# A change to a kernel

A Trainium2 kernel in raw Bass. Each change is traced through the code before it is run; then its result is given, and at the end why.

## The inputs

From the reference program:

~~~python
kernel_name = 'mk_decoder_preln_d1_seqx_r8_b0f0e4'
~~~

The reference program's inputs, by name, type and shape:

~~~text
x: float32 [64, 64, 128]
ctx_1024: float32 [64, 64, 128]
L0_attn_Wv: float32 [128, 128]
L0_attn_bv: float32 [128]
L0_attn_Wo: float32 [128, 128]
L0_attn_bo: float32 [128]
L0_ffn_router_w: float32 [7, 128]
L0_ffn_routing_bias: float32 [7]
L0_ffn_sw1: float32 [352, 128]
L0_ffn_sw2: float32 [128, 352]
L0_ffn_sw3: float32 [352, 128]
L0_ffn_ew1: float32 [7, 352, 128]
L0_ffn_ew2: float32 [7, 128, 352]
L0_ffn_ew3: float32 [7, 352, 128]
~~~

## The kernel

This version passes the check below. Parts that the changes do not touch are left out, as marked.

~~~python
from contextlib import ExitStack
import concourse.bass as bass
from concourse import mybir
P = 128
D = 128
S = 64
B = 64
H = 16
DK = D // H
NB = P // S
U = B // NB
G = 2
HG = H // G
HP = H // 2
E = 7
NE = E + 1
I = 352
NTOK = B * S
CH = 3
LAST = I - (CH - 1) * P
SLOTS = (NTOK + E * (P - 1)) // P
ROW = 2 * D + 2
WT, TOK = 2 * D, 2 * D + 1
VW = 2 * NB * (DK + 1)
VALL = 384
NOWHERE = 1.0e6
EPS = 1e-5
KNEE = 8.0
Q_KNEE = 1.0 + 2.718281828459045 ** -KNEE
F32 = mybir.dt.float32
I32 = mybir.dt.int32
ALU = mybir.AluOpType
ACT = mybir.ActivationFunctionType
AX = mybir.AxisListType
def build(nc, x, ctxk, ctxv, wv, bv, wo, bo, rw, rb, wup, wdn, ident, hmask, tri, small, tokens, out):
    ctx = ExitStack()
    with ctx:
        def sb(name, shape, dt=F32):
            return ctx.enter_context(nc.sbuf_tensor(name, shape, dt))
        sems = {}
        def sem(name):
            if name not in sems:
                sems[name] = ctx.enter_context(nc.semaphore(name))
            return sems[name]
        early = sb("early", [P, 3 * U * D])
        x_all = early[:, 0:U * D].rearrange("p (u d) -> p u d", u=U)
# ... lines 47 to 49 left out
        h_all = sb("h_all", [P, U, D])
        hT_all = sb("hT_all", [P, U, D])
# ... lines 52 to 55 left out
        rw_sb = sb("rw_sb", [P, E])
        bv_sb = sb("bv_sb", [P, D])
        bo_sb = sb("bo_sb", [P, D])
        rb_sb = sb("rb_sb", [P, E])
        id_sb = sb("id_sb", [P, P])
# ... lines 61 to 73 left out
        xn = {k: sb(f"xn_{k}", [P, D]) for k in "psx"}
        xnT = sb("xnT", [P, D])
        pn = sb("pn", [P, D])
# ... lines 77 to 79 left out
        v_bd = {k: [sb(f"v_bd_{k}{i}", [P, VALL]) for i in range(2)] for k in "sx"}
# ... lines 81 to 84 left out
        on = {k: sb(f"on_{k}", [P, HP, 2, DK]) for k in "sx"}
        orow = sb("orow", [P, D])
        onT = sb("onT", [P, D])
        att = sb("att", [P, D])
        hT = sb("hT", [P, D])
        logits = sb("logits", [P, U, E])
        bank = [ctx.enter_context(nc.psum_tensor(f"bank{i}", [P, 512], F32)) for i in range(8)]
# ... lines 92 to 94 left out
        ps_qT, ps_oT, ps_wo = (bank[7][:, i * P:(i + 1) * P] for i in range(3))
        ps_hT = bank[4][:, 0:P]
        ps_r = bank[5][:, 0:E]
# ... lines 98 to 106 left out
        ps_up = [bank[2], bank[3]]
        ps_gT = [bank[4], bank[5]]
        ps_y = [bank[6][:, 0:D], bank[7][:, 0:D]]
        ps_fhT = [bank[6][:, D:2 * D], bank[7][:, D:2 * D]]
        rt = {n: sb(f"rt_{n}", [P, U, E]) for n in ("l", "cl", "q", "pr", "t", "ml", "key", "eq", "oh")}
        r1 = {n: sb(f"r1_{n}", [P, U]) for n in ("max", "win", "p", "tw", "rtw", "c1", "pos")}
        meta = sb("meta", [P, U, 2])
# ... lines 114 to 119 left out
        ps_tot = bank[1][:, 0:E * U]
        load = lambda eng, dst, src, name: eng.dma_start(dst, src).then_inc(sem(name), 16)
        def at(unit):
            return unit + 1
        def steps(eng, body, n, head, tail):
            for t in range(head):
                body(t, t % 2)
            with eng.Fori(0, (n - head - tail) // 2) as i:
                for k in range(2):
                    body(i * 2 + (head + k), (head + k) % 2)
            for t in range(n - tail, n):
                body(t, t % 2)
        DELAY = {"p": 0, "s": 1, "w": 2, "x": 3, "r": 4}
        A_STEPS, A_PEEL, A_LOOP_END = U + 4, 6, U
        def phase_a(eng, body):
            def one(t, par, fixed):
                u = {k: t - d for k, d in DELAY.items()}
                parity = {k: (par - d) % 2 for k, d in DELAY.items()}
                live = lambda k, off=0: not fixed or 0 <= u[k] + off < U
                body(u, parity, live)
            for t in range(A_PEEL):
                one(t, t % 2, True)
            with eng.Fori(0, (A_LOOP_END - A_PEEL) // 2) as i:
                for k in range(2):
                    one(i * 2 + (A_PEEL + k), k % 2, False)
            for t in range(A_LOOP_END, A_STEPS):
                one(t, t % 2, True)
        def wait_apart(eng, name, value):
            value = value if isinstance(value, int) else eng.snap(eng.to_reg(value))
            eng.wait_ge(sem("ready"), 1)
            eng.wait_ge(sem(name), value)
        def early_unit(u):
            return isinstance(u, int) and u < 2
        def first_unit(u):
            return isinstance(u, int) and u < 1
        block = ctx.enter_context(nc.Block())
        o_dram = nc.dram_tensor("attention_out", (U, NB, H, S, DK), F32, kind="Internal").ap()
        o_rows = o_dram.rearrange("u b h q d -> (u b h q d)").rearrange("(u p c) -> u p c", p=P, c=D)
        hs_dram = nc.dram_tensor("sorted_rows", (SLOTS * P, ROW), F32, kind="Internal").ap()
# ... lines 159 to 184 left out
            def body(u, par, live):
                if live("s"):
                    sp.wait_ge(sem("s_on"), at(u["s"]))
                    for b in range(NB):
                        load(sp, o_dram[u["s"], b, :, :, :].rearrange("h q d -> q h d"),
                             on["s"][S * b:S * (b + 1), :, :, :].rearrange("p a c d -> p (a c) d"), "s_out")
                    sp.wait_ge(sem("s_out"), 16 * NB * at(u["s"]))
                    if not first_unit(u["s"]):
                        sp.wait_ge(sem("s_oT"), at(u["s"]) - 1)
                    load(sp, orow[:], o_rows[u["s"], :, :], "w_rows")
# ... lines 195 to 203 left out
        N_SMALL = 16 * 11
        ones_in_v = lambda v, h2: v[S * h2:S * (h2 + 1), 0:HP * VW].rearrange(
            "p (a b c d) -> p a b c d", a=HP, b=NB, c=2)[:, :, :, h2, DK:DK + 1]
        def v_slots(v, h2):
            return v[S * h2:S * (h2 + 1), 0:HP * VW].rearrange(
                "p (a b c d) -> p a b c d", a=HP, b=NB, c=2)[:, :, :, h2, 0:DK]
        @block.gpsimd
        def _(pool):
# ... lines 212 to 221 left out
            for k in "sx":
                for i in range(2):
                    for h2 in range(2):
                        nc.gpsimd.memset(ones_in_v(v_bd[k][i], h2), 1.0).then_inc(sem("v_ones"), 1)
            pool.wait_ge(sem("v_ones"), 8)
            pool.wait_ge(sem("ready"), 1)
            pool.wait_ge(sem("l_small"), N_SMALL)
            pool.wait_ge(sem("l_ctx"), 32)
            def rstd(k, u):
                pool.wait_ge(sem(f"{k}_ve"), at(u))
                nc.gpsimd.tensor_tensor(rs[k][:], ve[k][:], mhalf[:], ALU.pow).then_inc(sem(f"{k}_rs"), 1)
            def by_head(k, par, src, u):
                if not early_unit(u):
                    pool.wait_ge(sem(f"{k}_sc"), at(u) * 2 - 4)
                nc.gpsimd.tensor_tensor(
                    k_hd[k][par][:], src.unsqueeze(2).broadcast_to([P, G, HG, S]),
                    hmask_sb[:, 0:HG].unsqueeze(1).unsqueeze(3).broadcast_to([P, G, HG, S]),
                    ALU.mult).then_inc(sem(f"{k}_khd"), 1)
            def body(u, par, live):
                if live("p"):
                    rstd("p", u["p"])
                if live("w"):
                    by_head("x", par["w"], ck_all[:, u["w"], :].rearrange("p (g k) -> p g k", g=G), u["w"])
                    if not early_unit(u["w"]):
                        wait_apart(pool, "x_pv", at(u["w"]) * 2 - 4)
                    nc.gpsimd.tensor_tensor(
                        v_bd["x"][par["w"]][:, 0:HP * VW].rearrange("p (a c d) -> p a c d", c=2, d=DK + 1)[:, :, :, 0:DK],
                        cv_all[:, u["w"], :].rearrange("p (a d) -> p a d", d=DK).unsqueeze(2).broadcast_to([P, HP * NB, 2, DK]),
                        hmask_sb[:, HG:HG + 2].unsqueeze(1).unsqueeze(3).broadcast_to([P, HP * NB, 2, DK]),
                        ALU.mult).then_inc(sem("x_v"), 1)
                if live("p"):
                    pool.wait_ge(sem("p_pT"), at(u["p"]))
                    by_head("s", par["p"], pT[:, :, :], u["p"])
                if live("w"):
                    rstd("s", u["w"])
                if live("x"):
                    rstd("x", u["x"])
            phase_a(pool, body)
            pool.wait_ge(sem("prefilled"), 16)
            def send(n, p):
                wait_apart(pool, "f_y", at(n))
                pool.indirect_dma_start(
                    out=hs_dram, out_offset=bass.IndirectOffsetOnAxis(ap=place[p][:, 0:1], axis=0),
                    in_=rowb[p][:, :], in_offset=None).then_inc(sem(f"b_sent{p}"), 16)
            steps(pool, send, U, 0, 0)
            def put(s, p):
                wait_apart(pool, "f_y", at(s + U))
                pool.indirect_dma_start(
                    out=out, out_offset=bass.IndirectOffsetOnAxis(ap=token[p][:, 0:1], axis=0),
                    in_=yrow[p][:, :], in_offset=None,
                    bounds_check=NTOK - 1, oob_is_err=False).then_inc(sem(f"c_put{p}"), 16)
# ... lines 273 to 276 left out
        def _(pe):
# ... lines 278 to 280 left out
            def scores(k, par, u, g):
                if g == 0:
                    pe.wait_ge(sem(f"{k}_khd"), at(u))
                    pe.wait_ge(sem(f"{k}_qbd"), at(u))
                if not first_unit(u):
                    pe.wait_ge(sem(f"{k}_prT{g}"), at(u) - 1)
                nc.tensor.matmul(ps_s[k][g][:, :], q_bd[k][par][:, g, :],
                                 k_hd[k][par][:, g, :, :].rearrange("p h k -> p (h k)"),
                                 start=True, stop=True).then_inc(sem(f"{k}_sc"), 1)
            def turn(k, u, g):
                pe.wait_ge(sem(f"{k}_exp{g}"), at(u))
                for i in range(4):
                    last = nc.tensor.transpose(ps_s[k][g][:, i * P:(i + 1) * P],
                                               pr[k][:, g, 2 * i:2 * i + 2, :].rearrange("p h k -> p (h k)"), id_sb[:])
                last.then_inc(sem(f"{k}_turn{g}"), 1)
            def weigh(k, par, u, g):
                pe.wait_ge(sem(f"{k}_prT{g}"), at(u))
                if g == 0:
                    pe.wait_ge(sem(f"{k}_v"), at(u))
                    if not first_unit(u):
                        pe.wait_ge(sem(f"{k}_on"), at(u) - 1)
                    if k == "s" and not (isinstance(u, int) and u < 3):
                        pe.wait_ge(sem("r_hTall"), at(u) - 3)
                    if k == "x" and not first_unit(u):
                        pe.wait_ge(sem("r_log"), at(u) - 1)
                for i in range(4):
                    at_col = (4 * g + i) * VW
                    last = nc.tensor.matmul(ps_o[k][:, at_col:at_col + P], prT[k][:, g, i, :],
                                            v_bd[k][par][:, at_col:at_col + P], start=True, stop=True)
                last.then_inc(sem(f"{k}_pv"), 1)
            def body(u, par, live):
                if live("s"):
                    scores("s", par["s"], u["s"], 0)
                    scores("s", par["s"], u["s"], 1)
                if live("x"):
                    pe.wait_ge(sem("s_xn"), at(u["x"]))
                    nc.tensor.transpose(ps_qT, xn["s"][:], id_sb[:]).then_inc(sem("s_qT"), 1)
                if live("p"):
                    pe.wait_ge(sem("p_xn"), at(u["p"]))
                    if not first_unit(u["p"]):
                        pe.wait_ge(sem("p_pT"), at(u["p"]) - 1)
                    nc.tensor.transpose(ps_xT, xn["p"][:], id_sb[:]).then_inc(sem("p_xT"), 1)
                if live("r"):
                    pe.wait_ge(sem("x_xn"), at(u["r"]))
                    pe.wait_ge(sem("s_on"), min(at(u["r"]) + 2, U) if isinstance(u["r"], int) else at(u["r"]) + 2)
                    nc.tensor.transpose(ps_hT, xn["x"][:], id_sb[:]).then_inc(sem("r_hT"), 1)
                if live("p"):
                    pe.wait_ge(sem("p_xnT"), at(u["p"]))
                    nc.tensor.matmul(ps_p, xnT[:], wv_sb[:], start=True, stop=True).then_inc(sem("p_p"), 1)
                if live("r"):
                    pe.wait_ge(sem("r_hTs"), at(u["r"]))
                    nc.tensor.matmul(ps_r, hT[:], rw_sb[:], start=True, stop=True).then_inc(sem("r_r"), 1)
                if live("w"):
                    pe.wait_ge(sem("w_rows"), at(u["w"]) * 16)
                    if not first_unit(u["w"]):
                        pe.wait_ge(sem("x_qbd"), at(u["w"]) - 1)
                    nc.tensor.transpose(ps_oT, orow[:], id_sb[:]).then_inc(sem("s_oT"), 1)
                if live("x"):
                    scores("x", par["x"], u["x"], 0)
                if live("w"):
                    pe.wait_ge(sem("s_onT"), at(u["w"]))
                    nc.tensor.matmul(ps_wo, onT[:], wo_sb[:], start=True, stop=True).then_inc(sem("s_wo"), 1)
                if live("x"):
                    scores("x", par["x"], u["x"], 1)
                if live("s"):
                    turn("s", u["s"], 0)
                if live("p"):
                    pe.wait_ge(sem("p_pn"), at(u["p"]))
                    nc.tensor.transpose(ps_pT, pn[:], id_sb[:]).then_inc(sem("p_T"), 1)
                if live("s"):
                    turn("s", u["s"], 1)
                    weigh("s", par["s"], u["s"], 0)
                    weigh("s", par["s"], u["s"], 1)
                if live("x"):
                    turn("x", u["x"], 0)
                    turn("x", u["x"], 1)
                if live("x"):
                    weigh("x", par["x"], u["x"], 0)
                    weigh("x", par["x"], u["x"], 1)
            phase_a(pe, body)
            pe.wait_ge(sem("chosen"), 1)
            by_et = rt["oh"][:].rearrange("p u e -> p e u")
            nc.tensor.matmul(ps_pre, tri_sb[:, 0, :], by_et, start=True, stop=True)
            nc.tensor.matmul(ps_tot, tri_sb[:, 1, :], by_et, start=True, stop=True).then_inc(sem("counted"), 1)
            pe.wait_ge(sem("placed"), 1)
            pe.wait_ge(sem("l_w"), 16 * (1 + CH))
            def up(n, p, expert):
                if not early_unit(n):
                    pe.wait_ge(sem("f_act"), at(n) - 2)
                    pe.wait_ge(sem("f_g"), at(n) - 2)
                pe.wait_ge(sem("f_hT"), at(n))
                nc.tensor.matmul(ps_gate[p][:, 0:I], fhT[p][:], wup_sb[:, expert, 0:I],
                                 start=True, stop=True).then_inc(sem("f_gate"), 1)
                nc.tensor.matmul(ps_up[p][:, 0:I], fhT[p][:], wup_sb[:, expert, I:2 * I],
                                 start=True, stop=True).then_inc(sem("f_up"), 1)
            def turn_g(n, p):
                pe.wait_ge(sem("f_g"), at(n))
                if not early_unit(n):
                    pe.wait_ge(sem("f_gT"), at(n) - 2)
                for c in range(CH):
                    w = P if c < CH - 1 else LAST
                    last = nc.tensor.transpose(ps_gT[p][0:w, c * P:(c + 1) * P], gate[p][:, c * P:c * P + w], id_sb[:])
                last.then_inc(sem("f_turn"), 1)
            def down(n, p, expert):
                pe.wait_ge(sem("f_gT"), at(n))
                if not early_unit(n):
                    pe.wait_ge(sem("f_y"), at(n) - 2)
                for c in range(CH):
                    w = P if c < CH - 1 else LAST
                    last = nc.tensor.matmul(ps_y[p], gT[p][0:w, c, :], wdn_sb[0:w, expert, c, :],
                                            start=(c == 0), stop=(c == CH - 1))
                last.then_inc(sem("f_down"), 1)
            def shared(n, p):
                if not (isinstance(n, int) and n + 1 >= U):
                    up(n + 1, 1 - p, E)
                if not first_unit(n):
                    down(n - 1, 1 - p, E)
                turn_g(n, p)
# ... lines 399 to 401 left out
            def expert_of(s):
                return pe.value_load(slot_expert[0:1, s:s + 1] if isinstance(s, int) else slot_expert[0:1, bass.ds(s, 1)],
                                     min_val=0, max_val=E - 1)
            def to_hT(s, p):
                pe.wait_ge(sem("c_fx"), at(s))
                pe.wait_ge(sem("f_y"), at(s + U) - (2 if early_unit(s) else 4))
                nc.tensor.transpose(ps_fhT[p], fx[p][:], id_sb[:]).then_inc(sem("c_hT"), 1)
            def routed(s, p):
                tail = isinstance(s, int)
                if not (tail and s + 2 >= SLOTS):
                    to_hT(s + 2, p)
                if not (tail and s + 1 >= SLOTS):
                    up(s + (U + 1), 1 - p, expert_of(s + 1))
                if not first_unit(s):
                    if not (tail and s + 1 >= SLOTS):
                        pe.wait_ge(sem("f_hT"), at(s + U) + 1)
                    down(s + (U - 1), 1 - p, expert_of(s - 1))
                turn_g(s + U, p)
            to_hT(0, 0)
            to_hT(1, 1)
            up(U, 0, expert_of(0))
            steps(pe, routed, SLOTS, 2, 2)
            down(U + SLOTS - 1, (SLOTS - 1) % 2, expert_of(SLOTS - 1))
        @block.scalar
        def _(act):
            act.wait_ge(sem("zeros"), 1)
            def block_diagonal(k, par, u, src, wait):
                act.wait_ge(sem(wait), at(u))
                if k == "s":
                    if not early_unit(u):
                        act.wait_ge(sem("s_sc"), at(u) * 2 - 4)
                elif not first_unit(u):
                    act.wait_ge(sem("x_sc"), at(u) * 2 - 2)
                for g in range(G):
                    for b in range(NB):
                        last = nc.scalar.copy(q_bd[k][par][S * b:S * (b + 1), g, S * b:S * (b + 1)],
                                              src[S * g:S * (g + 1), S * b:S * (b + 1)])
                last.then_inc(sem(f"{k}_qbd"), 1)
            def exp(k, u, g):
                act.wait_ge(sem(f"{k}_sub{g}"), at(u))
                nc.scalar.activation(pr[k][:, g, :, :], pr[k][:, g, :, :], ACT.Exp,
                                     scale=float(DK) ** -0.5).then_inc(sem(f"{k}_exp{g}"), 1)
            def turned(k, u, g):
                act.wait_ge(sem(f"{k}_turn{g}"), at(u))
                if not first_unit(u):
                    act.wait_ge(sem(f"{k}_pv"), 2 * at(u) - 3 + g)
                nc.scalar.copy(prT[k][:, g, :, :].rearrange("p i q -> p (i q)"), ps_s[k][g][:, :]).then_inc(sem(f"{k}_prT{g}"), 1)
            def body(u, par, live):
                if live("x"):
                    block_diagonal("x", par["x"], u["x"], ps_qT, "s_qT")
                if live("p"):
                    act.wait_ge(sem("p_xT"), at(u["p"]))
                    nc.scalar.copy(xnT[:], ps_xT).then_inc(sem("p_xnT"), 1)
                if live("r"):
                    act.wait_ge(sem("r_hT"), at(u["r"]))
                    nc.scalar.copy(hT[:], ps_hT).then_inc(sem("r_hTs"), 1)
                    nc.scalar.copy(hT_all[:, u["r"], :], ps_hT).then_inc(sem("r_hTall"), 1)
                if live("w"):
                    act.wait_ge(sem("s_oT"), at(u["w"]))
                    nc.scalar.copy(onT[:], ps_oT).then_inc(sem("s_onT"), 1)
                if live("s"):
                    exp("s", u["s"], 0)
                    exp("s", u["s"], 1)
                    turned("s", u["s"], 0)
                if live("p"):
                    block_diagonal("s", par["p"], u["p"], ps_pT, "p_T")
                    if not first_unit(u["p"]):
                        act.wait_ge(sem("s_khd"), at(u["p"]) - 1)
                    for g in range(G):
                        for b in range(NB):
                            last = nc.scalar.copy(pT[S * b:S * (b + 1), g, :], ps_pT[S * g:S * (g + 1), S * b:S * (b + 1)])
                    last.then_inc(sem("p_pT"), 1)
                    if not early_unit(u["p"]):
                        act.wait_ge(sem("s_pv"), at(u["p"]) * 2 - 4)
                    for b in range(NB):
                        for h2 in range(2):
                            src = pn[S * b:S * (b + 1), :].rearrange("p (a c d) -> p a c d", a=HP, c=2)[:, :, h2, :]
                            last = nc.scalar.copy(v_slots(v_bd["s"][par["p"]], h2)[:, :, b, :], src)
                    last.then_inc(sem("s_v"), 1)
                if live("s"):
                    turned("s", u["s"], 1)
                if live("x"):
                    exp("x", u["x"], 0)
                    exp("x", u["x"], 1)
                    turned("x", u["x"], 0)
                    turned("x", u["x"], 1)
            phase_a(act, body)
            act.wait_ge(sem("clipped"), 1)
            nc.scalar.activation(rt["q"][:], rt["cl"][:], ACT.Exp, scale=-1.0).then_inc(sem("exped"), 1)
            def silu(n, p):
                act.wait_ge(sem("f_gate"), at(n))
                if not early_unit(n):
                    act.wait_ge(sem("f_turn"), at(n) - 2)
                nc.scalar.activation(gate[p][:], ps_gate[p][:, 0:I], ACT.Silu).then_inc(sem("f_act"), 1)
            def gate_turned(n, p):
                act.wait_ge(sem("f_turn"), at(n))
                if not early_unit(n):
                    act.wait_ge(sem("f_down"), at(n) - 2)
                nc.scalar.copy(gT[p][:, 0:CH - 1, :].rearrange("p c q -> p (c q)"), ps_gT[p][:, 0:(CH - 1) * P])
                nc.scalar.copy(gT[p][0:LAST, CH - 1, :], ps_gT[p][0:LAST, (CH - 1) * P:CH * P]).then_inc(sem("f_gT"), 1)
            def shared(n, p):
                if not (isinstance(n, int) and n + 1 >= U):
                    copy_hT(n + 1, 1 - p)
                silu(n, p)
                gate_turned(n, p)
            def copy_hT(n, p):
                if not early_unit(n):
                    act.wait_ge(sem("f_up"), at(n) - 2)
                nc.scalar.copy(fhT[p][:], hT_all[:, n, :]).then_inc(sem("f_hT"), 1)
            act.wait_ge(sem("r_hTall"), U)
            copy_hT(0, 0)
            steps(act, shared, U, 3, 1)
            def routed_hT(s, p):
                act.wait_ge(sem("c_hT"), at(s))
                act.wait_ge(sem("f_up"), at(s + U) - 2)
                nc.scalar.copy(fhT[p][:], ps_fhT[p]).then_inc(sem("f_hT"), 1)
            def routed(s, p):
                silu(s + U, p)
                if not (isinstance(s, int) and s + 2 >= SLOTS):
                    routed_hT(s + 2, p)
                gate_turned(s + U, p)
            routed_hT(0, 0)
            routed_hT(1, 1)
            steps(act, routed, SLOTS, 2, 2)
        @block.vector
        def _(dve):
            done = [0]
            def link(ins):
                done[0] += 1
                ins.then_inc(sem("chain"), 1)
                dve.wait_ge(sem("chain"), done[0])
            def stats(k, src, u):
                nc.vector.bn_stats(st[k][:], src).then_inc(sem(f"{k}_st"), 1)
                wait_apart(dve, f"{k}_st", at(u))
                nc.vector.bn_aggr(mv[k][:], st[k][:]).then_inc(sem(f"{k}_mv"), 1)
                dve.wait_ge(sem(f"{k}_mv"), at(u))
                nc.vector.tensor_scalar(ve[k][:], mv[k][:, 1:2], EPS, None, ALU.add).then_inc(sem(f"{k}_ve"), 1)
            def normed(k, src, u):
                dve.wait_ge(sem(f"{k}_rs"), at(u))
                nc.vector.tensor_scalar(xn[k][:], src, mv[k][:, 0:1], rs[k][:, 0:1], ALU.subtract, ALU.mult).then_inc(sem(f"{k}_xn"), 1)
            def soften(k, u, g):
                dve.wait_ge(sem(f"{k}_sc"), 2 * at(u) - 1 + g)
                sc = ps_s[k][g][:, :].rearrange("p (h k) -> p h k", h=HG)
                nc.vector.tensor_reduce(mx[k][:, g, :], sc, AX.X, ALU.max).then_inc(sem(f"{k}_mx"), 1)
                dve.wait_ge(sem(f"{k}_mx"), 2 * at(u) - 1 + g)
                if not first_unit(u):
                    dve.wait_ge(sem(f"{k}_turn{g}"), at(u) - 1)
                nc.vector.tensor_tensor(pr[k][:, g, :, :], sc, mx[k][:, g, :].unsqueeze(2).broadcast_to([P, HG, S]),
                                        ALU.subtract).then_inc(sem(f"{k}_sub{g}"), 1)
            def normalise(k, u):
                dve.wait_ge(sem(f"{k}_pv"), 2 * at(u))
                o = [ps_o[k][S * b:S * (b + 1), 0:HP * VW].rearrange("p (a b c d) -> p a b c d", a=HP, b=NB, c=2)[:, :, b, :, :]
                     for b in range(NB)]
                for b in range(NB):
                    last = nc.vector.reciprocal(rden[k][S * b:S * (b + 1), :, :], o[b][:, :, :, DK])
                last.then_inc(sem(f"{k}_rden"), 1)
                dve.wait_ge(sem(f"{k}_rden"), at(u))
                if k == "s" and not first_unit(u):
                    dve.wait_ge(sem("s_out"), 16 * NB * (at(u) - 1))
                for b in range(NB):
                    rows = slice(S * b, S * (b + 1))
                    last = nc.vector.tensor_tensor(on[k][rows, :, :, :], o[b][:, :, :, 0:DK],
                                                   rden[k][rows, :, :].unsqueeze(3).broadcast_to([S, HP, 2, DK]), ALU.mult)
                last.then_inc(sem(f"{k}_on"), 1)
            def body(u, par, live):
                if live("p"):
                    xu = x_all[:, u["p"], :]
                    stats("p", xu, u["p"])
                if live("s"):
                    soften("s", u["s"], 0)
                if live("p"):
                    if not first_unit(u["p"]):
                        dve.wait_ge(sem("p_xT"), at(u["p"]) - 1)
                    normed("p", xu, u["p"])
                if live("s"):
                    soften("s", u["s"], 1)
                if live("p"):
                    dve.wait_ge(sem("p_p"), at(u["p"]))
                    if not first_unit(u["p"]):
                        dve.wait_ge(sem("p_T"), at(u["p"]) - 1)
                        dve.wait_ge(sem("s_v"), at(u["p"]) - 1)
                    nc.vector.tensor_tensor(pn[:], ps_p, bv_sb[:], ALU.add).then_inc(sem("p_pn"), 1)
                if live("x"):
                    soften("x", u["x"], 0)
                if live("w"):
                    xs = x_all[:, u["w"], :]
                    dve.wait_ge(sem("s_wo"), at(u["w"]))
                    nc.vector.tensor_tensor(att[:], ps_wo, bo_sb[:], ALU.add).then_inc(sem("s_att"), 1)
                    dve.wait_ge(sem("s_att"), at(u["w"]))
                    nc.vector.tensor_tensor(xs, xs, att[:], ALU.add).then_inc(sem("s_x"), 1)
                    wait_apart(dve, "s_x", at(u["w"]))
                    stats("s", xs, u["w"])
                if live("x"):
                    soften("x", u["x"], 1)
                if live("r"):
                    dve.wait_ge(sem("r_r"), at(u["r"]))
                    nc.vector.tensor_copy(logits[:, u["r"], :], ps_r).then_inc(sem("r_log"), 1)
                if live("s"):
                    normalise("s", u["s"])
                if live("x"):
                    normalise("x", u["x"])
                if live("w"):
                    normed("s", xs, u["w"])
                if live("x"):
                    xx = x_all[:, u["x"], :]
                    dve.wait_ge(sem("x_on"), at(u["x"]))
                    nc.vector.tensor_tensor(xx, xx, on["x"][:].rearrange("p a b d -> p (a b d)"), ALU.add).then_inc(sem("x_x"), 1)
                    wait_apart(dve, "x_x", at(u["x"]))
                    stats("x", xx, u["x"])
                    normed("x", xx, u["x"])
                    dve.wait_ge(sem("x_xn"), at(u["x"]))
                    nc.vector.tensor_copy(h_all[:, u["x"], :], xn["x"][:]).then_inc(sem("x_h"), 1)
            dve.wait_ge(sem("l_small"), N_SMALL)
            dve.wait_ge(sem("l_x0"), 16)
            dve.wait_ge(sem("l_x1"), 16)
# ... lines 617 to 620 left out
            link(nc.vector.tensor_tensor(rt["l"][:], logits[:], bcu(rb_sb[:, :]), ALU.add))
            nc.vector.tensor_scalar(rt["cl"][:], rt["l"][:], -50.0, 50.0, ALU.max, ALU.min).then_inc(sem("clipped"), 1)
            dve.wait_ge(sem("exped"), 1)
            link(nc.vector.tensor_scalar(rt["q"][:], rt["q"][:], 1.0, None, ALU.add))
# ... lines 625 to 665 left out
            def gated(n, p):
                dve.wait_ge(sem("f_act"), at(n))
                dve.wait_ge(sem("f_up"), at(n))
                nc.vector.tensor_tensor(gate[p][:], gate[p][:], ps_up[p][:, 0:I], ALU.mult).then_inc(sem("f_g"), 1)
            def shared_row(n, p, sent):
                if sent is not None:
                    dve.wait_ge(sem(f"b_sent{p}"), sent)
                nc.vector.tensor_copy(rowb[p][:, 0:D], h_all[:, n, :])
                nc.vector.tensor_copy(rowb[p][:, WT:ROW], meta[:, n, :])
                nc.vector.tensor_copy(place[p][:], r1["pos"][:, n:n + 1] if isinstance(n, int) else r1["pos"][:, bass.ds(n, 1)])
                dve.wait_ge(sem("f_down"), at(n))
                nc.vector.scalar_tensor_tensor(
                    rowb[p][:, D:2 * D], ps_y[p], r1["c1"][:, n:n + 1] if isinstance(n, int) else r1["c1"][:, bass.ds(n, 1)],
                    x_all[:, n, :], ALU.mult, ALU.add).then_inc(sem("f_y"), 1)
                dve.wait_ge(sem("f_y"), at(n))
            def b_step(n, p, sent):
                gated(n, p)
                if not first_unit(n):
                    shared_row(n - 1, 1 - p, sent)
            dve.wait_ge(sem("placed"), 1)
            PEEL = 4
            for n in range(PEEL):
                b_step(n, n % 2, 16 * ((n - 1) // 2) if n >= 3 else None)
            with dve.Fori(0, (U - PEEL) // 2) as i:
                for k in range(2):
                    b_step(i * 2 + (PEEL + k), k, i * 16 + 16 * ((PEEL + k - 1) // 2))
            shared_row(U - 1, (U - 1) % 2, 16 * ((U - 1) // 2))
            def routed_in(s, p, landed):
                dve.wait_ge(sem(f"c_row{p}"), landed)
                if not early_unit(s):
                    dve.wait_ge(sem("c_hT"), at(s) - 2)
                nc.vector.tensor_copy(fx[p][:], hs_all[:, s, 0:D]).then_inc(sem("c_fx"), 1)
            def routed_row(s, p, put):
                if put is not None:
                    dve.wait_ge(sem(f"c_put{p}"), put)
                nc.vector.tensor_copy(token[p][:], hs_all[:, s, TOK:ROW])
                dve.wait_ge(sem("f_down"), at(s + U))
                nc.vector.scalar_tensor_tensor(yrow[p][:], ps_y[p], hs_all[:, s, WT:WT + 1], hs_all[:, s, D:2 * D],
                                               ALU.mult, ALU.add).then_inc(sem("f_y"), 1)
                dve.wait_ge(sem("f_y"), at(s + U))
            def c_step(s, p, landed, put):
                gated(s + U, p)
                if landed is not None:
                    routed_in(s + 2, p, landed)
                if not first_unit(s):
                    routed_row(s - 1, 1 - p, put)
            routed_in(0, 0, 16)
            routed_in(1, 1, 16)
            for s in range(PEEL):
                c_step(s, s % 2, 16 * ((s + 2) // 2 + 1), 16 * ((s - 1) // 2) if s >= 3 else None)
            with dve.Fori(0, (SLOTS - 2 - PEEL) // 2) as i:
                for k in range(2):
                    c_step(i * 2 + (PEEL + k), k, i * 16 + 16 * ((PEEL + k + 2) // 2 + 1), i * 16 + 16 * ((PEEL + k - 1) // 2))
            for s in range(SLOTS - 2, SLOTS):
                c_step(s, s % 2, None, 16 * ((s - 1) // 2))
            routed_row(SLOTS - 1, (SLOTS - 1) % 2, 16 * ((SLOTS - 1) // 2))
def kernel(**inputs):
# ... lines 723 to 747 left out
    aps = [nc.dram_tensor(k, v.shape, mybir.dt.from_np(v.dtype), kind="ExternalInput").ap() for k, v in arrays.items()]
    out = nc.dram_tensor("out", (NTOK, D), F32, kind="ExternalOutput").ap()
# ... lines 750 to 753 left out
~~~

## The check

Each version is built for the chip and then run in the instruction-level simulator with its race detector on. The run must end, and the outputs must be finite and agree with the reference within bounds. A version can fail by a data race, a semaphore race, a deadlock, NaN or inf, wrong values, a read of memory that it has not written, or a refusal by the build. The simulator fills memory that was never written with NaN and refuses most reads of bytes that still belong to an earlier tile.

## Change 1, to the kernel above

~~~diff
--- before.py
+++ after.py
@@ -85,7 +85,6 @@
         on = {k: sb(f"on_{k}", [P, HP, 2, DK]) for k in "sx"}
         orow = sb("orow", [P, D])
         onT = sb("onT", [P, D])
-        att = sb("att", [P, D])
         hT = sb("hT", [P, D])
         logits = sb("logits", [P, U, E])
         bank = [ctx.enter_context(nc.psum_tensor(f"bank{i}", [P, 512], F32)) for i in range(8)]
@@ -107,7 +106,7 @@
         ps_up = [bank[2], bank[3]]
         ps_gT = [bank[4], bank[5]]
         ps_y = [bank[6][:, 0:D], bank[7][:, 0:D]]
-        ps_fhT = [bank[6][:, D:2 * D], bank[7][:, D:2 * D]]
+        ps_fhT = [bank[4][:, CH * P:], bank[5][:, CH * P:]]
         rt = {n: sb(f"rt_{n}", [P, U, E]) for n in ("l", "cl", "q", "pr", "t", "ml", "key", "eq", "oh")}
         r1 = {n: sb(f"r1_{n}", [P, U]) for n in ("max", "win", "p", "tw", "rtw", "c1", "pos")}
         meta = sb("meta", [P, U, 2])
@@ -129,8 +128,8 @@
                     body(i * 2 + (head + k), (head + k) % 2)
             for t in range(n - tail, n):
                 body(t, t % 2)
-        DELAY = {"p": 0, "s": 1, "w": 2, "x": 3, "r": 4}
-        A_STEPS, A_PEEL, A_LOOP_END = U + 4, 6, U
+        DELAY = {"n": 0, "p": 1, "s": 2, "w": 3, "x": 4, "r": 5}
+        A_STEPS, A_PEEL, A_LOOP_END = U + 5, 6, U
         def phase_a(eng, body):
             def one(t, par, fixed):
                 u = {k: t - d for k, d in DELAY.items()}
@@ -238,8 +237,8 @@
                     hmask_sb[:, 0:HG].unsqueeze(1).unsqueeze(3).broadcast_to([P, G, HG, S]),
                     ALU.mult).then_inc(sem(f"{k}_khd"), 1)
             def body(u, par, live):
-                if live("p"):
-                    rstd("p", u["p"])
+                if live("r"):
+                    rstd("x", u["r"])
                 if live("w"):
                     by_head("x", par["w"], ck_all[:, u["w"], :].rearrange("p (g k) -> p g k", g=G), u["w"])
                     if not early_unit(u["w"]):
@@ -249,13 +248,17 @@
                         cv_all[:, u["w"], :].rearrange("p (a d) -> p a d", d=DK).unsqueeze(2).broadcast_to([P, HP * NB, 2, DK]),
                         hmask_sb[:, HG:HG + 2].unsqueeze(1).unsqueeze(3).broadcast_to([P, HP * NB, 2, DK]),
                         ALU.mult).then_inc(sem("x_v"), 1)
+                    rstd("s", u["w"])
                 if live("p"):
                     pool.wait_ge(sem("p_pT"), at(u["p"]))
                     by_head("s", par["p"], pT[:, :, :], u["p"])
-                if live("w"):
-                    rstd("s", u["w"])
-                if live("x"):
-                    rstd("x", u["x"])
+                    pool.wait_ge(sem("p_xn"), at(u["p"]))
+                    nc.gpsimd.tensor_tensor(x_all[:, u["p"], :], x_all[:, u["p"], :], bo_sb[:], ALU.add).then_inc(sem("p_xb"), 1)
+                if live("r"):
+                    wait_apart(pool, "x_xn", at(u["r"]))
+                    nc.gpsimd.tensor_copy(h_all[:, u["r"], :], xn["x"][:]).then_inc(sem("x_h"), 1)
+                if live("n"):
+                    rstd("p", u["n"])
             phase_a(pool, body)
             pool.wait_ge(sem("prefilled"), 16)
             def send(n, p):
@@ -309,9 +312,6 @@
                                             v_bd[k][par][:, at_col:at_col + P], start=True, stop=True)
                 last.then_inc(sem(f"{k}_pv"), 1)
             def body(u, par, live):
-                if live("s"):
-                    scores("s", par["s"], u["s"], 0)
-                    scores("s", par["s"], u["s"], 1)
                 if live("x"):
                     pe.wait_ge(sem("s_xn"), at(u["x"]))
                     nc.tensor.transpose(ps_qT, xn["s"][:], id_sb[:]).then_inc(sem("s_qT"), 1)
@@ -320,41 +320,44 @@
                     if not first_unit(u["p"]):
                         pe.wait_ge(sem("p_pT"), at(u["p"]) - 1)
                     nc.tensor.transpose(ps_xT, xn["p"][:], id_sb[:]).then_inc(sem("p_xT"), 1)
-                if live("r"):
-                    pe.wait_ge(sem("x_xn"), at(u["r"]))
-                    pe.wait_ge(sem("s_on"), min(at(u["r"]) + 2, U) if isinstance(u["r"], int) else at(u["r"]) + 2)
-                    nc.tensor.transpose(ps_hT, xn["x"][:], id_sb[:]).then_inc(sem("r_hT"), 1)
+                if live("s"):
+                    scores("s", par["s"], u["s"], 0)
                 if live("p"):
                     pe.wait_ge(sem("p_xnT"), at(u["p"]))
                     nc.tensor.matmul(ps_p, xnT[:], wv_sb[:], start=True, stop=True).then_inc(sem("p_p"), 1)
-                if live("r"):
-                    pe.wait_ge(sem("r_hTs"), at(u["r"]))
-                    nc.tensor.matmul(ps_r, hT[:], rw_sb[:], start=True, stop=True).then_inc(sem("r_r"), 1)
                 if live("w"):
                     pe.wait_ge(sem("w_rows"), at(u["w"]) * 16)
                     if not first_unit(u["w"]):
                         pe.wait_ge(sem("x_qbd"), at(u["w"]) - 1)
                     nc.tensor.transpose(ps_oT, orow[:], id_sb[:]).then_inc(sem("s_oT"), 1)
-                if live("x"):
-                    scores("x", par["x"], u["x"], 0)
+                if live("s"):
+                    scores("s", par["s"], u["s"], 1)
                 if live("w"):
                     pe.wait_ge(sem("s_onT"), at(u["w"]))
                     nc.tensor.matmul(ps_wo, onT[:], wo_sb[:], start=True, stop=True).then_inc(sem("s_wo"), 1)
                 if live("x"):
-                    scores("x", par["x"], u["x"], 1)
-                if live("s"):
-                    turn("s", u["s"], 0)
+                    scores("x", par["x"], u["x"], 0)
                 if live("p"):
                     pe.wait_ge(sem("p_pn"), at(u["p"]))
                     nc.tensor.transpose(ps_pT, pn[:], id_sb[:]).then_inc(sem("p_T"), 1)
-                if live("s"):
+                if live("x"):
+                    scores("x", par["x"], u["x"], 1)
+                if live("s"):
+                    turn("s", u["s"], 0)
                     turn("s", u["s"], 1)
+                if live("r"):
+                    pe.wait_ge(sem("x_xn"), at(u["r"]))
+                    pe.wait_ge(sem("s_on"), min(at(u["r"]) + 2, U) if isinstance(u["r"], int) else at(u["r"]) + 2)
+                    nc.tensor.transpose(ps_hT, xn["x"][:], id_sb[:]).then_inc(sem("r_hT"), 1)
+                if live("s"):
                     weigh("s", par["s"], u["s"], 0)
                     weigh("s", par["s"], u["s"], 1)
+                if live("r"):
+                    pe.wait_ge(sem("r_hTs"), at(u["r"]))
+                    nc.tensor.matmul(ps_r, hT[:], rw_sb[:], start=True, stop=True).then_inc(sem("r_r"), 1)
                 if live("x"):
                     turn("x", u["x"], 0)
                     turn("x", u["x"], 1)
-                if live("x"):
                     weigh("x", par["x"], u["x"], 0)
                     weigh("x", par["x"], u["x"], 1)
             phase_a(pe, body)
@@ -404,23 +407,25 @@
                                      min_val=0, max_val=E - 1)
             def to_hT(s, p):
                 pe.wait_ge(sem("c_fx"), at(s))
-                pe.wait_ge(sem("f_y"), at(s + U) - (2 if early_unit(s) else 4))
+                pe.wait_ge(sem("f_gT"), U if isinstance(s, int) and s < 3 else at(s + U) - 4)
+                if not early_unit(s):
+                    pe.wait_ge(sem("f_hT"), at(s + U) - 2)
                 nc.tensor.transpose(ps_fhT[p], fx[p][:], id_sb[:]).then_inc(sem("c_hT"), 1)
             def routed(s, p):
                 tail = isinstance(s, int)
-                if not (tail and s + 2 >= SLOTS):
-                    to_hT(s + 2, p)
                 if not (tail and s + 1 >= SLOTS):
                     up(s + (U + 1), 1 - p, expert_of(s + 1))
+                if not (tail and s + 3 >= SLOTS):
+                    to_hT(s + 3, 1 - p)
                 if not first_unit(s):
-                    if not (tail and s + 1 >= SLOTS):
-                        pe.wait_ge(sem("f_hT"), at(s + U) + 1)
                     down(s + (U - 1), 1 - p, expert_of(s - 1))
+                pe.wait_ge(sem("f_hT"), min(at(s + U) + 2, U + SLOTS) if tail else at(s + U) + 2)
                 turn_g(s + U, p)
             to_hT(0, 0)
             to_hT(1, 1)
             up(U, 0, expert_of(0))
-            steps(pe, routed, SLOTS, 2, 2)
+            to_hT(2, 0)
+            steps(pe, routed, SLOTS, 2, 4)
             down(U + SLOTS - 1, (SLOTS - 1) % 2, expert_of(SLOTS - 1))
         @block.scalar
         def _(act):
@@ -452,17 +457,22 @@
                 if live("p"):
                     act.wait_ge(sem("p_xT"), at(u["p"]))
                     nc.scalar.copy(xnT[:], ps_xT).then_inc(sem("p_xnT"), 1)
-                if live("r"):
-                    act.wait_ge(sem("r_hT"), at(u["r"]))
-                    nc.scalar.copy(hT[:], ps_hT).then_inc(sem("r_hTs"), 1)
-                    nc.scalar.copy(hT_all[:, u["r"], :], ps_hT).then_inc(sem("r_hTall"), 1)
                 if live("w"):
                     act.wait_ge(sem("s_oT"), at(u["w"]))
                     nc.scalar.copy(onT[:], ps_oT).then_inc(sem("s_onT"), 1)
                 if live("s"):
                     exp("s", u["s"], 0)
+                if live("p"):
+                    act.wait_ge(sem("p_pn"), at(u["p"]))
+                    if not early_unit(u["p"]):
+                        act.wait_ge(sem("s_pv"), at(u["p"]) * 2 - 4)
+                    for b in range(NB):
+                        for h2 in range(2):
+                            src = pn[S * b:S * (b + 1), :].rearrange("p (a c d) -> p a c d", a=HP, c=2)[:, :, h2, :]
+                            last = nc.scalar.copy(v_slots(v_bd["s"][par["p"]], h2)[:, :, b, :], src)
+                    last.then_inc(sem("s_v"), 1)
+                if live("s"):
                     exp("s", u["s"], 1)
-                    turned("s", u["s"], 0)
                 if live("p"):
                     block_diagonal("s", par["p"], u["p"], ps_pT, "p_T")
                     if not first_unit(u["p"]):
@@ -471,17 +481,16 @@
                         for b in range(NB):
                             last = nc.scalar.copy(pT[S * b:S * (b + 1), g, :], ps_pT[S * g:S * (g + 1), S * b:S * (b + 1)])
                     last.then_inc(sem("p_pT"), 1)
-                    if not early_unit(u["p"]):
-                        act.wait_ge(sem("s_pv"), at(u["p"]) * 2 - 4)
-                    for b in range(NB):
-                        for h2 in range(2):
-                            src = pn[S * b:S * (b + 1), :].rearrange("p (a c d) -> p a c d", a=HP, c=2)[:, :, h2, :]
-                            last = nc.scalar.copy(v_slots(v_bd["s"][par["p"]], h2)[:, :, b, :], src)
-                    last.then_inc(sem("s_v"), 1)
-                if live("s"):
+                if live("s"):
+                    turned("s", u["s"], 0)
                     turned("s", u["s"], 1)
                 if live("x"):
                     exp("x", u["x"], 0)
+                if live("r"):
+                    act.wait_ge(sem("r_hT"), at(u["r"]))
+                    nc.scalar.copy(hT[:], ps_hT).then_inc(sem("r_hTs"), 1)
+                    nc.scalar.copy(hT_all[:, u["r"], :], ps_hT).then_inc(sem("r_hTall"), 1)
+                if live("x"):
                     exp("x", u["x"], 1)
                     turned("x", u["x"], 0)
                     turned("x", u["x"], 1)
@@ -499,30 +508,37 @@
                     act.wait_ge(sem("f_down"), at(n) - 2)
                 nc.scalar.copy(gT[p][:, 0:CH - 1, :].rearrange("p c q -> p (c q)"), ps_gT[p][:, 0:(CH - 1) * P])
                 nc.scalar.copy(gT[p][0:LAST, CH - 1, :], ps_gT[p][0:LAST, (CH - 1) * P:CH * P]).then_inc(sem("f_gT"), 1)
-            def shared(n, p):
-                if not (isinstance(n, int) and n + 1 >= U):
-                    copy_hT(n + 1, 1 - p)
-                silu(n, p)
-                gate_turned(n, p)
             def copy_hT(n, p):
                 if not early_unit(n):
                     act.wait_ge(sem("f_up"), at(n) - 2)
                 nc.scalar.copy(fhT[p][:], hT_all[:, n, :]).then_inc(sem("f_hT"), 1)
+            def shared(n, p):
+                if not (isinstance(n, int) and n + 1 >= U):
+                    silu(n + 1, 1 - p)
+                if not (isinstance(n, int) and n + 3 >= U):
+                    copy_hT(n + 3, 1 - p)
+                gate_turned(n, p)
             act.wait_ge(sem("r_hTall"), U)
             copy_hT(0, 0)
-            steps(act, shared, U, 3, 1)
+            copy_hT(1, 1)
+            silu(0, 0)
+            copy_hT(2, 0)
+            steps(act, shared, U, 3, 3)
             def routed_hT(s, p):
                 act.wait_ge(sem("c_hT"), at(s))
                 act.wait_ge(sem("f_up"), at(s + U) - 2)
                 nc.scalar.copy(fhT[p][:], ps_fhT[p]).then_inc(sem("f_hT"), 1)
             def routed(s, p):
-                silu(s + U, p)
-                if not (isinstance(s, int) and s + 2 >= SLOTS):
-                    routed_hT(s + 2, p)
+                if not (isinstance(s, int) and s + 1 >= SLOTS):
+                    silu(s + (U + 1), 1 - p)
+                if not (isinstance(s, int) and s + 3 >= SLOTS):
+                    routed_hT(s + 3, 1 - p)
                 gate_turned(s + U, p)
             routed_hT(0, 0)
             routed_hT(1, 1)
-            steps(act, routed, SLOTS, 2, 2)
+            silu(U, 0)
+            routed_hT(2, 0)
+            steps(act, routed, SLOTS, 3, 3)
         @block.vector
         def _(dve):
             done = [0]
@@ -564,53 +580,55 @@
                                                    rden[k][rows, :, :].unsqueeze(3).broadcast_to([S, HP, 2, DK]), ALU.mult)
                 last.then_inc(sem(f"{k}_on"), 1)
             def body(u, par, live):
-                if live("p"):
-                    xu = x_all[:, u["p"], :]
-                    stats("p", xu, u["p"])
                 if live("s"):
                     soften("s", u["s"], 0)
-                if live("p"):
-                    if not first_unit(u["p"]):
-                        dve.wait_ge(sem("p_xT"), at(u["p"]) - 1)
-                    normed("p", xu, u["p"])
-                if live("s"):
-                    soften("s", u["s"], 1)
                 if live("p"):
                     dve.wait_ge(sem("p_p"), at(u["p"]))
                     if not first_unit(u["p"]):
                         dve.wait_ge(sem("p_T"), at(u["p"]) - 1)
                         dve.wait_ge(sem("s_v"), at(u["p"]) - 1)
                     nc.vector.tensor_tensor(pn[:], ps_p, bv_sb[:], ALU.add).then_inc(sem("p_pn"), 1)
+                if live("r"):
+                    if not first_unit(u["r"]):
+                        dve.wait_ge(sem("r_hT"), at(u["r"]) - 1)
+                        dve.wait_ge(sem("x_h"), at(u["r"]) - 1)
+                    normed("x", x_all[:, u["r"], :], u["r"])
+                if live("w"):
+                    xs = x_all[:, u["w"], :]
+                    dve.wait_ge(sem("p_xb"), at(u["w"]))
+                    dve.wait_ge(sem("s_wo"), at(u["w"]))
+                    nc.vector.tensor_tensor(xs, ps_wo, xs, ALU.add).then_inc(sem("s_x"), 1)
+                if live("s"):
+                    soften("s", u["s"], 1)
+                if live("w"):
+                    wait_apart(dve, "s_x", at(u["w"]))
+                    stats("s", xs, u["w"])
                 if live("x"):
                     soften("x", u["x"], 0)
                 if live("w"):
-                    xs = x_all[:, u["w"], :]
-                    dve.wait_ge(sem("s_wo"), at(u["w"]))
-                    nc.vector.tensor_tensor(att[:], ps_wo, bo_sb[:], ALU.add).then_inc(sem("s_att"), 1)
-                    dve.wait_ge(sem("s_att"), at(u["w"]))
-                    nc.vector.tensor_tensor(xs, xs, att[:], ALU.add).then_inc(sem("s_x"), 1)
-                    wait_apart(dve, "s_x", at(u["w"]))
-                    stats("s", xs, u["w"])
+                    if not first_unit(u["w"]):
+                        dve.wait_ge(sem("s_qT"), at(u["w"]) - 1)
+                    normed("s", xs, u["w"])
                 if live("x"):
                     soften("x", u["x"], 1)
+                if live("n"):
+                    stats("p", x_all[:, u["n"], :], u["n"])
+                if live("s"):
+                    normalise("s", u["s"])
                 if live("r"):
                     dve.wait_ge(sem("r_r"), at(u["r"]))
                     nc.vector.tensor_copy(logits[:, u["r"], :], ps_r).then_inc(sem("r_log"), 1)
-                if live("s"):
-                    normalise("s", u["s"])
+                if live("n"):
+                    if not first_unit(u["n"]):
+                        dve.wait_ge(sem("p_xT"), at(u["n"]) - 1)
+                    normed("p", x_all[:, u["n"], :], u["n"])
                 if live("x"):
                     normalise("x", u["x"])
-                if live("w"):
-                    normed("s", xs, u["w"])
-                if live("x"):
                     xx = x_all[:, u["x"], :]
                     dve.wait_ge(sem("x_on"), at(u["x"]))
                     nc.vector.tensor_tensor(xx, xx, on["x"][:].rearrange("p a b d -> p (a b d)"), ALU.add).then_inc(sem("x_x"), 1)
                     wait_apart(dve, "x_x", at(u["x"]))
                     stats("x", xx, u["x"])
-                    normed("x", xx, u["x"])
-                    dve.wait_ge(sem("x_xn"), at(u["x"]))
-                    nc.vector.tensor_copy(h_all[:, u["x"], :], xn["x"][:]).then_inc(sem("x_h"), 1)
             dve.wait_ge(sem("l_small"), N_SMALL)
             dve.wait_ge(sem("l_x0"), 16)
             dve.wait_ge(sem("l_x1"), 16)
@@ -679,16 +697,21 @@
                     x_all[:, n, :], ALU.mult, ALU.add).then_inc(sem("f_y"), 1)
                 dve.wait_ge(sem("f_y"), at(n))
             def b_step(n, p, sent):
-                gated(n, p)
+                if not (isinstance(n, int) and n + 1 >= U):
+                    gated(n + 1, 1 - p)
                 if not first_unit(n):
                     shared_row(n - 1, 1 - p, sent)
             dve.wait_ge(sem("placed"), 1)
+            dve.wait_ge(sem("x_h"), U)
+            gated(0, 0)
             PEEL = 4
             for n in range(PEEL):
                 b_step(n, n % 2, 16 * ((n - 1) // 2) if n >= 3 else None)
-            with dve.Fori(0, (U - PEEL) // 2) as i:
+            with dve.Fori(0, (U - PEEL - 2) // 2) as i:
                 for k in range(2):
                     b_step(i * 2 + (PEEL + k), k, i * 16 + 16 * ((PEEL + k - 1) // 2))
+            for n in range(U - 2, U):
+                b_step(n, n % 2, 16 * ((n - 1) // 2))
             shared_row(U - 1, (U - 1) % 2, 16 * ((U - 1) // 2))
             def routed_in(s, p, landed):
                 dve.wait_ge(sem(f"c_row{p}"), landed)
@@ -704,19 +727,22 @@
                                                ALU.mult, ALU.add).then_inc(sem("f_y"), 1)
                 dve.wait_ge(sem("f_y"), at(s + U))
             def c_step(s, p, landed, put):
-                gated(s + U, p)
+                if not (isinstance(s, int) and s + 1 >= SLOTS):
+                    gated(s + (U + 1), 1 - p)
                 if landed is not None:
-                    routed_in(s + 2, p, landed)
+                    routed_in(s + 4, p, landed)
                 if not first_unit(s):
                     routed_row(s - 1, 1 - p, put)
-            routed_in(0, 0, 16)
-            routed_in(1, 1, 16)
+            for s in range(3):
+                routed_in(s, s % 2, 16 * (s // 2 + 1))
+            gated(U, 0)
+            routed_in(3, 1, 32)
             for s in range(PEEL):
-                c_step(s, s % 2, 16 * ((s + 2) // 2 + 1), 16 * ((s - 1) // 2) if s >= 3 else None)
-            with dve.Fori(0, (SLOTS - 2 - PEEL) // 2) as i:
+                c_step(s, s % 2, 16 * ((s + 4) // 2 + 1), 16 * ((s - 1) // 2) if s >= 3 else None)
+            with dve.Fori(0, (SLOTS - 4 - PEEL) // 2) as i:
                 for k in range(2):
-                    c_step(i * 2 + (PEEL + k), k, i * 16 + 16 * ((PEEL + k + 2) // 2 + 1), i * 16 + 16 * ((PEEL + k - 1) // 2))
-            for s in range(SLOTS - 2, SLOTS):
+                    c_step(i * 2 + (PEEL + k), k, i * 16 + 16 * ((PEEL + k + 4) // 2 + 1), i * 16 + 16 * ((PEEL + k - 1) // 2))
+            for s in range(SLOTS - 4, SLOTS):
                 c_step(s, s % 2, None, 16 * ((s - 1) // 2))
             routed_row(SLOTS - 1, (SLOTS - 1) % 2, 16 * ((SLOTS - 1) // 2))
 def kernel(**inputs):
~~~

### Trace

1. Hunks in order.
 - `att` is dropped.
 - `ps_fhT` moves from banks 6/7 to `bank[4][:, CH * P:]` and `bank[5][:, CH * P:]`.
 - `DELAY` gains stage `n`; `A_STEPS` becomes U+5.
 - Pool: reordered `rstd`, new `x_all += bo_sb` (`p_xb`), and the `h_all` copy (`x_h`).
 - PE phase A is reordered; `to_hT`, `routed` and the `steps` tail change.
 - ACT phase A is reordered; `copy_hT`, `silu` and `routed_hT` run further ahead.
 - DVE phase A is reordered, `att` is folded away, and `gated` and `routed_in` run ahead with new loop bounds.

2. Constants: U = 32, SLOTS = (4096+889)//128 = 38. Phase A peels t = 0..5, loops 13 times over t = 6..31, then tails 32..36. In the loop n = t ≤ 31 and r = t-5 ≥ 1, so every stage is live, and no dynamic unit needed an omitted first-unit wait (x ≥ 2, s ≥ 4). Parities follow `(par - d) % 2`. Bounds hold.

3. Is `x_all += bo_sb` ordered? Pool waits `p_xn` at(p), and that `normed` follows the statistics read of the same unit. DVE's next touch waits `p_xb` at(w). The loads are ordered through DVE's `l_x0`/`l_x1` waits; Pool itself waits `l_small`. The result x+bo+wo is the same sum as before. `tensor_tensor(xs, ps_wo, xs)` has one PSUM input, which the Trainium skill's PSUM page permits. Pool's operands are all SBUF.

4. Is `xn["x"]` overwritten too early? Unit t-5 is normalised in step t; DVE first waits `r_hT` and `x_h` at(r)-1, covering PE's transpose and Pool's copy. `rs["x"]` is rewritten after `x_ve`, which DVE issues after the earlier `normed`; `ve["x"]` is rewritten after DVE has waited `x_rs`. `h_all` is read in phase B after `dve.wait_ge(sem("x_h"), U)`. `xn["s"]` waits `s_qT` at(w)-1 and `xn["p"]` waits `p_xT` at(n)-1. All are guarded.

5. Bank 7 holds `ps_qT`, `ps_oT`, `ps_wo`. The write of `ps_qT` for x = t-4 waits `s_xn`, later than DVE's `ps_wo` read for that unit. `ps_oT` waits `x_qbd` at(w)-1 = t-3, the copy-out of that `ps_qT`. `ps_wo` waits `s_onT`. The chain has no gap.

6. Do `ps_hT` and `ps_r` meet attention output? The layout of `ps_o` is left out; its waits suggest banks 4 and 5. At step t, `ps_hT` for r = t-5 waits `s_on` ≥ t-2, that is the previous s unit. The following `weigh` of s = t-2 waits `r_hTall` ≥ t-4 = at(r). At t=5 this is 1, matching unit 0. For `ps_r`, `x_xn` at(r) comes after `normalise("x", r)`, and `weigh("x", t-4)` waits `r_log` ≥ t-4. In tail steps 34 and 35 no s unit protects the second ACT read of `ps_hT`, but PE's `turn` for x waits `x_exp1`, which ACT issues after both copies. That closes the tail.

7. Can phase A deadlock? In a full step:
 - ACT's `block_diagonal("x")` needs only the opening `s_qT`; `xnT` then lets `p_p` run.
 - DVE does soften s0 and `pn`; `normed("x")` needs Pool's first `rstd`, whose statistics are from the previous step.
 - PE runs oT, scores s1, wo; ACT supplies `onT` before its exponentials. DVE then reaches soften s1, so exp s1 can run.
 - PE's pT transpose needs `pn`, already done. Scores x1 follow, then turns of s.
 - ACT reaches the r copies after exp x0, whose soften precedes `normalise("s")`. Thus `weigh("s")` is released before DVE waits for it.
 - Pool's final `rstd("p")` waits on statistics placed before `normalise("s")`; its earlier pT wait needs only earlier ACT work.

 No cycle appears. Step 0 has only stage n and step 36 only stage r; both run.

8. The other buffers: `v_bd["s"]` waits two units back on `s_pv`; `pn` waits both `p_T` and `s_v`; `pT` waits `s_khd`. The moved `s_v` copy now waits `p_pn` itself rather than inheriting it from `p_T`. Nothing is left bare there.

9. Phase B look-ahead. ACT runs copies 0 and 1, `silu(0)`, copy 2, then shared(n). Copy n+3 waits `f_up` ≥ n+2, which is the read of `fhT` by unit n+1. `silu(n+1)` waits `f_turn` ≥ n. At n=0 copy 3 waits 2, supplied by PE's `up(1)`. ACT steps give 3 + 26 + 3 = 32. DVE gives 4 + 26 + 2 = 32; at n=4 the sent value is 16, at n=29 it is 224, equal to 16*((n-1)//2). `gated(n+1)` needs `silu(n+1)`, which ACT issues before waiting on `turn_g(n)`, and `turn_g(n)` needs `gated(n)` from the prior DVE step. PE's lines 399 to 401 are left out; its printed `shared` matches this order. No cycle is visible.

10. Phase C banks: does PE write `ps_fhT` while ACT reads `ps_gT` there? `routed(s)` issues `to_hT(s+3, 1-p)`, waiting `f_gT` ≥ s+U, so `gate_turned(s+U-1)`, the last reader of bank 1-p, is complete. It also waits `f_hT` ≥ s+U+2, so the earlier row s+1 in that bank was copied. `turn_g(s+U, p)` waits `f_hT` ≥ s+U+3, so row s+2 in bank p was read. For s=0: 32, 34 and 35. For s=35: min(70, 70). Rows 0..2 wait `f_gT` ≥ 32, and row 2 additionally waits `f_hT` ≥ 33. Columns 384:512 are 128 wide and the transposes do not accumulate. Both directions are guarded. The removed wait before `down` in `routed` guarded `ps_fhT` in banks 6/7, which no longer exists; `ps_y` retains `f_y`.

11. Phase C progress and counts. PE gives 2 + 32 + 4 = 38; ACT gives 3 + 32 + 3; DVE gives 4 + 30 + 4. Start: DVE's `routed_in(2)` needs `c_hT` ≥ 1, from row 0. PE's `to_hT(2)` needs `f_hT` 33, from ACT's row 0 copy. `up(32)` precedes it, so ACT's row 2 copy gets `f_up` 33. In `routed(0)`, `to_hT(3)` needs `c_fx` 4, after `gated(32)`, which only needs `silu(32)` and `f_up` 33. `turn_g(32)` needs the row 2 copy, which ACT makes before entering its steps. In a middle step, ACT's row s+3 copy needs PE's `up(s+U+1)` and `to_hT(s+3)`, both before PE's `turn_g`; `to_hT(s+3)` needs DVE `routed_in(s+3)` from c_step(s-1). Last dynamic s=33 loads row 37. `c_row` targets equal 16*((s+4)//2+1); SP's loading lines are left out and cannot be checked.

12. Weighing: no printed line shows a fault. The riskiest access is `ps_fhT` sharing banks with `ps_gT`; it is closed by the `f_gT` and `f_hT` waits in `to_hT` together with the `f_hT` wait before `turn_g`. Residual doubt lies in omitted SP and PE lines. The forecast is that the version passes.

Verdict before the run: it passes the check (chance of passing: 83 in 100).

### Result

The version passed the check.

## Why change 1 passed

A near version failed with a data race:

~~~text
RaceCondition: Single-core race (core 0)
READ(h_all) without proper synchronization with prior op WRITE(h_all) which is Pool instruction #279, but this READ is only synchronized with Pool instructions through #278.
Prior Instruction I-469 :  PL TensorCopy wait:S[x_xn]>=32 out=[dt.float32@h_all_set+3968:[[4096, 128], [1, 128]]] in=[dt.float32@xn_x_set:[[128, 128], [1, 128]]]  update:S[x_h]++1
Current Instruction I-3450 : DVE TensorCopy wait:S[b_sent1]>=240 out=[dt.float32@rowb1_set:[[258, 128], [1, 128]]] in=[dt.float32@h_all_set+3968:[[4096, 128], [1, 128]]] 
~~~

From that version to this one:

~~~diff
--- before.py
+++ after.py
@@ -703,4 +703,5 @@
                     shared_row(n - 1, 1 - p, sent)
             dve.wait_ge(sem("placed"), 1)
+            dve.wait_ge(sem("x_h"), U)
             gated(0, 0)
             PEEL = 4
~~~

The delicate move is the `h_all` write. The old kernel copied `xn["x"]` into `h_all` on DVE, and DVE's `shared_row` read it. Now Pool copies it with `nc.gpsimd.tensor_copy(h_all[:, u["r"], :], ...)`, so the read crosses engines.

In phase A, `dve.wait_ge(sem("x_h"), at(u["r"]) - 1)` guards only the reuse of `xn["x"]`. At the last unit, r = 31, it demands 31 of 32 increments. The copy of unit 31 is therefore left uncovered. `dve.wait_ge(sem("x_h"), U)` before `gated(0, 0)` demands all 32.

The near version differs by exactly that line. Its message names Pool's copy at `h_all_set+3968`, which is 31*128, and DVE's read at the same offset, synchronised only through Pool #278 and not #279. The reader's wait `b_sent1>=240` is 16*15, the final `shared_row`. That wait counts completed sends of earlier rows, and the message shows that it did not count as covering the copy. The rule fits the message: a reader on another engine than the writer needs a wait that covers the writer. The GPSIMD page agrees that completion gates whatever waits on the instruction's semaphore.

The bank sharing of `ps_fhT` with `ps_gT` is held separately, by `f_gT` and `f_hT` in `to_hT` and by the `f_hT` wait before `turn_g`.

The trace in hindsight. The trace forecast a pass, and step 4 decided the point that the near version exposes: "`h_all` is read in phase B after `dve.wait_ge(sem("x_h"), U)`". Step 12 ranked `ps_fhT` as the riskiest access instead; step 10's counts for it recompute correctly (32, 34 and 35 at s = 0; 70 at s = 35). 

Step 6 inferred the banks of `ps_o` from its waits, step 9 passed over the left-out PE lines, and step 11 left SP's `c_row` loads open. The pass settles these for this simulator run only; behaviour on the chip is not run.

To carry over. When a copy moves from the engine that later reads its result to another engine, check that the reader waits for the last increment: a loop wait of `at(u) - 1` that protects the source's reuse leaves the final unit uncovered.
